# A change to a kernel

A Trainium2 kernel in raw Bass. Each change is traced through the code before it is run; then its result is given, and at the end why.

## The inputs

From the reference program:

~~~python
kernel_name = 'mk_prb_d4_jaxref_r8_6cdce6'
~~~

The reference program's inputs, by name, type and shape:

~~~text
L0_attn_x: float32 [2, 512, 256]
L0_attn_q_kernel: float32 [256, 256]
L0_attn_k_kernel: float32 [256, 64]
L0_attn_v_kernel: float32 [256, 64]
L0_attn_out_kernel: float32 [256, 256]
L0_ffn_router_w: float32 [256, 8]
L0_ffn_w1: float32 [8, 256, 512]
L0_ffn_v1: float32 [8, 256, 512]
L0_ffn_w2: float32 [8, 512, 256]
L1_attn_wq: float32 [256, 256]
L1_attn_bq: float32 [256]
L1_attn_wk: float32 [256, 256]
L1_attn_bk: float32 [256]
L1_attn_wv: float32 [256, 256]
L1_attn_bv: float32 [256]
L1_attn_wo: float32 [256, 256]
L1_attn_bo: float32 [256]
L1_ffn_SU_ug: float32 [256]
L1_ffn_SU_dp: float32 [1024]
L1_ffn_Wscale_ug: float32 [2048]
L1_ffn_Wscale_dp: float32 [256]
L1_ffn_W_up: float32 [1024, 256]
L1_ffn_W_gate: float32 [1024, 256]
L1_ffn_W_down: float32 [256, 1024]
L2_attn_Wq: float32 [256, 256]
L2_attn_bq: float32 [256]
L2_attn_Wk: float32 [256, 256]
L2_attn_bk: float32 [256]
L2_attn_Wv: float32 [256, 256]
L2_attn_bv: float32 [256]
L2_attn_Wo: float32 [256, 256]
L2_attn_bo: float32 [256]
L2_ffn_Wg: float32 [8, 256]
L2_ffn_W1: float32 [8, 128, 256]
L2_ffn_W2: float32 [8, 256, 128]
L2_ffn_W3: float32 [8, 128, 256]
L2_ffn_bias: float32 [8]
L3_attn_W_qkvz: float32 [256, 12288]
L3_attn_W_ba: float32 [256, 64]
L3_attn_conv_kernel: float32 [4, 1, 8192]
L3_attn_A_log: float32 [32]
L3_attn_dt_bias: float32 [32]
L3_attn_norm_weight: float32 [128]
L3_attn_W_out: float32 [4096, 256]
L3_ffn_lut: float32 [16]
L3_ffn_gate_idx: int32 [688, 256]
L3_ffn_up_idx: int32 [688, 256]
L3_ffn_down_idx: int32 [256, 688]
~~~

## The kernel

This version passes the check below. Parts that the changes do not touch are left out, as marked.

~~~python
from contextlib import ExitStack
import numpy as np
import concourse.bass as bass
from concourse import mybir
F32 = mybir.dt.float32
I32 = mybir.dt.int32
U32 = mybir.dt.uint32
ALU = mybir.AluOpType
ACT = mybir.ActivationFunctionType
AX = mybir.AxisListType
P = 128
B, T, C = 2, 512, 256
N = B * T
KC = C // P
TT = N // P
NH, HD = 16, 16
HP = 32
HG = P // HP
NG = NH // HG
# ... lines 20 to 37 left out
    def buf(self, name, shape, dtype=F32):
        return self.ctx.enter_context(self.nc.sbuf_tensor(f"{self.name}_{name}", shape, dtype))
# ... lines 40 to 42 left out
def layer_norm(nc, name, ps, x, xn, mean_of, ident, ahead=None):
    with Stage(nc, name) as s:
        square = s.buf("square", [P, KC, N])
# ... lines 46 to 48 left out
        var_ready, std_ready, rstd_ready, spread, normed = (
            s.sem("var_ready"), s.sem("std_ready"), s.sem("rstd_ready"), s.sem("spread"), s.sem("normed"))
        eps_ready = s.sem("eps_ready")
        ST = T // P
        with nc.Block() as block:
# ... lines 54 to 59 left out
            def _(pe):
# ... lines 61 to 72 left out
                for b in range(B):
                    pe.wait_ge(rstd_ready, b + 1)
                    for q in range(ST):
                        tt = b * ST + q
# ... lines 77 to 80 left out
            def _(dve):
# ... lines 82 to 92 left out
                for b in range(B):
                    dve.wait_ge(spread, b + 1)
                    dve.wait_ge(squared, KC * (b + 1))
                    for k in range(KC):
                        part = slice(b * T, (b + 1) * T)
                        dve.tensor_tensor(xn[:, k, part], xn[:, k, part], ps[:, 2 * B + b, :],
                                          ALU.mult).then_inc(normed, 1)
# ... lines 100 to 118 left out
    def __init__(self, s, d, weights, first, entries, buf=None):
        self.weights, self.first, self.d = weights, first, d
        buf = buf or s.buf
# ... lines 122 to 137 left out
        part = slice(q * LOOKED // 4, (q + 1) * LOOKED // 4)
# ... lines 139 to 144 left out
class Routing:
# ... lines 146 to 159 left out
        self.pick, self.part = s.buf("pick", [P, TOP, TT, E_ALL]), s.buf("part", [P, TOP, TT, E_ALL])
# ... lines 161 to 202 left out
        for tt in range(TT):
# ... lines 204 to 207 left out
    def turn_rows(self, pe, ps, bank, xn, ident, p):
        if p >= 2:
            pe.wait_ge(self.row_ready, p - 1)
        for tt in (2 * p, 2 * p + 1):
            for k in range(KC):
                at = tt % 2 * C + k * P
# ... lines 214 to 229 left out
    def take_rows(self, act, ps, bank, p):
        act.wait_ge(self.rows_psum, p + 1)
        of = ps[:, bank, :].rearrange("p (t c) -> p t c", c=C)
        act.activation(self.row[:, :, 2 * p:2 * p + 2, 0:C], of.unsqueeze(1).broadcast_to([P, TOP, 2, C]),
                       ACT.Copy).then_inc(self.row_ready, 1)
# ... lines 235 to 246 left out
        for tt in range(TT):
# ... lines 248 to 250 left out
        for tt in range(TT):
# ... lines 252 to 321 left out
    def scatter(self, pool, tt):
# ... lines 323 to 327 left out
        for k in range(TOP):
            pool.indirect_dma_start(self.rows, bass.IndirectOffsetOnAxis(self.slots[:, k, tt:tt + 1], 0),
                                    self.row[:, k, tt, :], None).then_inc(self.scattered, 16)
# ... lines 331 to 334 left out
def rope_and_experts(nc, whole, ps, d, x, xn, ident, looked_up):
    with Stage(nc, "a0") as s:
        route = Routing(nc, s, whole, d, "f0", False)
        rows = route.rows
        FF = 512
        FT = FF // P
# ... lines 341 to 343 left out
        def at(name, shape, kb, dtype=F32):
# ... lines 345 to 347 left out
        rope, square = at("rope", [P, 2, T], 8), at("square", [P, 4, T], 12)
# ... lines 349 to 361 left out
        gated, gt = at("gated", [P, 2, FF], 139.5), at("gt", [P, 2, FT, P], 143.5)
# ... lines 363 to 387 left out
        ST = T // P
# ... lines 389 to 411 left out
        with nc.Block() as block:
            @block.sync
            def _(sp):
# ... lines 415 to 425 left out
                PARTS = ((0, "f0_w1", KC), (KC * FF, "f0_w3", KC), (2 * KC * FF, "f0_w2", FT))
                def load_part(e, j):
                    first, name, parts = PARTS[j]
# ... lines 429 to 645 left out
            def _(act):
# ... lines 647 to 652 left out
                for t in range(NT):
                    kind, b, g = tile(t)
                    act.wait_ge(proj_ready, t + 1)
                    act.activation(qk[:, b * NG + g, kind, :], ps[:, t % 3, :], ACT.Copy).then_inc(raw_ready, 1)
                    if t >= NG and g == 0:
                        act.wait_ge(summed, t // NG)
                    act.activation(square[:, g, :], ps[:, t % 3, :], ACT.Square).then_inc(sq_ready, 1)
# ... lines 660 to 672 left out
                def take_x(i):
# ... lines 674 to 676 left out
                    act.activation(xt[:, i % 2, :, :].rearrange("p k t -> p (k t)"),
                                   ps[:, XT, 0:C], ACT.Copy).then_inc(xt_ready, 1)
                def silu(i):
                    act.wait_ge(h_psum, i + 1)
                    if i >= 2:
                        act.wait_ge(gated_ready, i - 1)
                    act.activation(act_h[:, i % 2, :], ps[:, H1 + i % 2, :], ACT.Silu).then_inc(silu_ready, 1)
                def take_gated(i):
# ... lines 685 to 687 left out
                    act.activation(gt[:, i % 2, :, :].rearrange("p f t -> p (f t)"), ps[:, GT, :],
                                   ACT.Copy).then_inc(gt_ready, 1)
# ... lines 690 to 706 left out
            def _(pool):
                def add_squares(r):
                    pool.wait_ge(sq_ready, NG * r + 2)
                    pool.tensor_tensor(square[:, 0, :], square[:, 0, :], square[:, 1, :], ALU.add).then_inc(half_summed, 1)
                    pool.wait_ge(sq_ready, NG * r + 4)
                    pool.tensor_tensor(square[:, 2, :], square[:, 2, :], square[:, 3, :], ALU.add).then_inc(half_summed, 1)
# ... lines 713 to 715 left out
                    pool.tensor_tensor(squares[:, :], square[:, 0, :], square[:, 2, :], ALU.add).then_inc(summed, 1)
# ... lines 717 to 733 left out
                for tt in range(TT):
                    pool.wait_ge(probs_used, HG * (4 + 3 * tt))
# ... lines 736 to 744 left out
            def _(dve):
# ... lines 746 to 751 left out
                for b in range(B):
                    for g in range(NG):
                        first = (b * NG + g) * ST
                        of = ps[:, V_BANK, b * 256:(b + 1) * 256].rearrange("p (s g e) -> p s g e", s=ST, g=NG)
                        cp = dve.tensor_copy(values[:, first:first + ST, 0:HD], of[:, :, g, :])
                cp.then_inc(values_ready, 1)
# ... lines 758 to 799 left out
                def add_out(b, m):
                    dve.wait_ge(out_ready, b * KC + m + 1)
                    part = x[:, m, b * T:(b + 1) * T]
                    dve.tensor_tensor(part, part, ps[:, OUT_BANK[b * KC + m], :], ALU.add).then_inc(added, 1)
# ... lines 804 to 832 left out
def alibi_attention(nc, ps, d, x, xn, norm, then):
    with Stage(nc, "a1") as s:
# ... lines 835 to 874 left out
        ST = T // P
        UNITS = 2 * ST
        NI = B * NG
        ALL_UNITS = NI * UNITS
        SETS, RING = 3, 6
        Q_BANK, K_BANK = 6, 7
        TOP_ROW = HD + 2
# ... lines 882 to 885 left out
        with nc.Block() as block:
# ... lines 887 to 892 left out
            def _(pe):
# ... lines 894 to 911 left out
                def project_v(t):
# ... lines 913 to 915 left out
                    for half in range(2):
                        tt = 2 * t + half
# ... lines 918 to 1022 left out
            def _(act):
# ... lines 1024 to 1031 left out
                def take_top(i):
# ... lines 1033 to 1035 left out
                    act.activation(top_rows[:, i % 2, :], ps[:, Q_BANK, :], ACT.Copy).then_inc(top_taken, 1)
                def take_v(t):
# ... lines 1038 to 1040 left out
                    act.activation(values[:, 2 * t:2 * t + 2, :, 0:HD],
                                   ps[:, K_BANK, :].rearrange("p (t h e) -> p t h e", t=2, h=NH),
                                   ACT.Copy).then_inc(v_taken, 1)
# ... lines 1044 to 1055 left out
                def copy_mixed(i):
# ... lines 1057 to 1059 left out
                    act.activation(mixed[:, i % 2, :], ps[:, Q_BANK + i % 2, :], ACT.Copy).then_inc(mixed_ready, 1)
# ... lines 1061 to 1104 left out
            def _(dve):
# ... lines 1106 to 1108 left out
                def row_top(n):
# ... lines 1110 to 1113 left out
                    at = 2 * half * HP + TOP_ROW
# ... lines 1115 to 1128 left out
                for n in range(ALL_UNITS):
                    i, kt, half = pair(n)
                    dve.wait_ge(score_psum, n + 1)
                    at = ps[:, banks(ALL_UNITS + n), 0:P]
# ... lines 1133 to 1148 left out
def linear_and_experts(nc, whole, ps, d, x, xn, ident, norm, rows):
    with Stage(nc, "a2") as s:
# ... lines 1151 to 1153 left out
        FF = 128
# ... lines 1155 to 1168 left out
        XS, DEEP = 6, 3
        xs, xt = s.buf("xs", [P, XS, ROW]), s.buf("xt", [P, DEEP, KC, P])
        act_h, gated, gt = s.buf("act_h", [P, 2, FF]), s.buf("gated", [P, DEEP, FF]), s.buf("gt", [P, DEEP, P])
# ... lines 1172 to 1187 left out
        RING, ROW_BANK, ROUTE_BANK = 5, 5, 7
# ... lines 1189 to 1193 left out
        with nc.Block() as block:
# ... lines 1195 to 1217 left out
            def _(pe):
# ... lines 1219 to 1263 left out
                def turn_gated(i):
# ... lines 1265 to 1269 left out
                    pe.transpose(ps[:, GT[i % 2], 0:P], gated[:, i % DEEP, :], ident[:, :]).then_inc(gt_psum, 1)
# ... lines 1271 to 1300 left out
                def turn_sums(b):
                    for m in range(KC):
                        for q in range(TT // B):
                            tt = b * TT // B + q
                            pe.wait_ge(both_added, tt // 2 + 1)
# ... lines 1306 to 1313 left out
            def _(act):
# ... lines 1315 to 1319 left out
                for t in range(NT):
                    kind, m, b = tile(t)
                    act.wait_ge(proj_ready, t + 1)
                    at = ps[:, t % RING, :]
# ... lines 1324 to 1327 left out
                    act.activation(expo[:, n, :], at, ACT.Exp, bias=bias[:, kind, m:m + 1]).then_inc(exp_ready, 1)
                    act.activation(relu[:, n, :], at, ACT.Relu, bias=bias[:, kind, m:m + 1]).then_inc(relu_ready, 1)
                    n += 1
                def take_x(i):
# ... lines 1332 to 1334 left out
                    act.activation(xt[:, i % DEEP, :, :].rearrange("p k t -> p (k t)"), ps[:, XT[i % 2], 0:C],
                                   ACT.Copy).then_inc(xt_ready, 1)
                def silu(i):
                    act.wait_ge(h_psum, i + 1)
                    if i >= 2:
                        act.wait_ge(gated_ready, i - 1)
                    act.activation(act_h[:, i % 2, :], ps[:, H[i % 2], 0:FF], ACT.Silu).then_inc(silu_ready, 1)
# ... lines 1342 to 1357 left out
            def _(pool):
# ... lines 1359 to 1362 left out
                for tt in range(TT):
                    for k in range(TOP):
                        pool.indirect_dma_start(got[:, k, tt, :], None, y_dram, bass.IndirectOffsetOnAxis(
                            route.slots[:, k, tt:tt + 1], 0)).then_inc(got_loaded[tt // 2], 16)
# ... lines 1367 to 1431 left out
class HadamardWeights:
    INTER = 1024
    def __init__(self, s, d):
        FT = self.INTER // P
# ... lines 1436 to 1446 left out
        for to, of in ((self.su_ug, "f1_su_ug"), (self.had, "hadamard"), (self.su_dp, "f1_su_dp"),
                       (self.sc_up, "f1_sc_up"), (self.sc_gate, "f1_sc_gate"), (self.sc_dp, "f1_sc_dp")):
            sp.dma_start(to[:, :], d[of]).then_inc(self.small, 16)
        sp.dma_start(self.raw[:, :, :], d["f1_w_down"].rearrange("(f p) n -> p f n", p=P)).then_inc(self.down_loaded, 16)
        for to, of in ((self.gate, "f1_w_gate"), (self.up, "f1_w_up")):
# ... lines 1452 to 1454 left out
        for n, (of, to) in enumerate(((self.raw, self.mid), (self.mid, self.raw), (self.raw, self.mid))):
# ... lines 1456 to 1462 left out
def hadamard_layer(nc, s, ps, d, x, xn, looked_up, weights):
    INTER = 1024
    FT = INTER // P
# ... lines 1466 to 1472 left out
    act_h, gated = s.buf("act_h", [P, 2, T]), s.buf("gated", [P, 4, T])
# ... lines 1474 to 1480 left out
    with nc.Block() as block:
# ... lines 1482 to 1522 left out
        def _(act):
            for q in range(4):
                act.wait_ge(w_psum, q + 1)
                act.activation(w_down[:, 2 * q:2 * q + 2, :].rearrange("p f n -> p (f n)"), ps[:, 4 + q, :],
                               ACT.Copy, scale=1.0 / 32).then_inc(w_ready, 1)
# ... lines 1528 to 1537 left out
        def _(dve):
# ... lines 1539 to 1548 left out
            for t in range(TILES):
# ... lines 1550 to 1553 left out
                dve.scalar_tensor_tensor(gated[:, t % 4, :], ps[:, 2 + t % 2, :], sc_both[:, f:f + 1],
# ... lines 1555 to 1563 left out
KH, VPK = 16, 2
VH = KH * VPK
TAPS = 4
CH = T // P
PR = B * VPK
def delta_and_looked_up(nc, ps, d, x, xn, norm, looked_up):
    K_G, K_NBETA, K_BETA, K_NEG, K_LEFT, K_END, K_GC = range(7)
# ... lines 1571 to 1576 stand in the diff
    NB = P // SB
    Q4 = [slice(k * HP, (k + 1) * HP) for k in range(4)]
    FIRST, SECOND = slice(0, P // 2), slice(P // 2, P)
# ... lines 1580 to 1583 left out
    with Stage(nc, "a3") as s:
# ... lines 1585 to 1622 left out
        zs = s.buf("zs", [P, 2, TT, VPK * P])
        low, decay, grown = (s.buf(n, [P, PR, P]) for n in ("low", "decay", "grown"))
        gc_turned, gc_rows = s.buf("gc_turned", [P, 2, P]), s.buf("gc_rows", [P, 2, PR, P])
        v0, v0_off = s.buf("v0", [P, 3, PR, P]), s.buf("v0_off", [P, 3, PR, HP])
# ... lines 1627 to 1635 stand in the diff
        act_h = [of[:, :, :].rearrange("p r t -> p (r t)") for of in (sq, out_t)]
        f_gated = [of[:, :, :].rearrange("p r t -> p (r t)") for of in (xf, xnorm, state, rest)]
# ... lines 1638 to 1643 left out
        (filled_raw, cleared) = sems("filled_raw", "cleared")
# ... lines 1645 to 1658 left out
        (zh_ready, th_ready, wc_psum, wc_ready, c_psum, inv_ready) = sems(
            "zh_ready", "th_ready", "wc_psum", "wc_ready", "c_psum", "inv_ready")
        (ks_psum, rest_ready, x_psum, vnew_ready, o_psum, ds_psum, state_ready) = sems(
            "ks_psum", "rest_ready", "x_psum", "vnew_ready", "o_psum", "ds_psum", "state_ready")
        (xf_ready, sq_ready, var_ready, rstd_ready, xnorm_ready, ot_psum, ot_ready, y_psum, added) = sems(
# ... lines 1664 to 1669 left out
        BG, BK, BT, BO, BW, BZ, BH, BR = range(8)
# ... lines 1671 to 1678 left out
        def bank(n):
            return ps[:, n, :].rearrange("p (r t) -> p r t", r=PR)
        def narrow(n):
            return ps[:, n, 0:PR * HP].rearrange("p (r t) -> p r t", r=PR)
        def upper(n):
            return ps[:, n, PR * P // 2:].rearrange("p (r t) -> p r t", r=PR)
        def lower(n):
            return ps[:, n, 0:PR * P // 2].rearrange("p (r t) -> p r t", r=PR)
        def gate(kind, w, r):
            tt, vh = r // VPK * CH + w % CH, w // CH * VPK + r % VPK
# ... lines 1689 to 1691 left out
        def made(w):
            return 0 <= w < W
# ... lines 1694 to 1708 left out
        with nc.Block() as block:
            @block.sync
            def _(sp):
# ... lines 1712 to 1719 left out
                def spread(w):
                    sp.wait_ge(v0_ready, PR * (w + 1))
                    sp.dma_start(v_dram[w % 2, 0:P * PR * P].rearrange("(p r c) -> p r c", p=P, r=PR),
                                 v0[:, w % 3, :, :]).then_inc(v0_stored, 16)
                    if w >= 1:
                        sp.wait_ge(off_loaded, 64 * w)
                    for k in range(4):
                        of = slice(k * HP, k * HP + SB)
                        sp.dma_start(v0_off[of, w % 3, :, SB:],
                                     v0[of, w % 3, :, k * HP + SB:(k + 1) * HP]).then_inc(off_loaded, 16)
# ... lines 1730 to 1756 left out
                for w in range(-2, W):
# ... lines 1758 to 1763 left out
                        load_qkv(sp, h + 2)
# ... lines 1765 to 1771 stand in the diff
                        load_gates(w + 3)
# ... lines 1773 to 1776 left out
                for c in range(CH):
                    sp.wait_ge(added, W - CH + c + 1)
# ... lines 1779 to 1784 left out
            def _(pe):
# ... lines 1786 to 1793 left out
                def project_z(g, n, to):
# ... lines 1795 to 1801 stand in the diff
                                           start=k == 0, stop=k == KC - 1)
                    mm.then_inc(z_ready, 1)
                def part(w, n):
                    parts = parts_of(w)
                    if n >= len(parts):
                        return
                    if n % 2 == 0:
                        at = bg_parts.index(parts[n])
                        if at:
                            wait_part(pe, bg_parts[at - 1])
                    elif n == 1:
                        pe.wait_ge(v0_ready, PR * (w + 3))
                        pe.wait_ge(at_ready, w + 3)
                    else:
                        wait_part(pe, parts[n - 2])
                    g, t = parts[n]
                    if t < 8:
                        project(g, t, (BG, BK)[n % 2])
                    else:
                        project_z(g, t - 8, (BG, BK)[n % 2])
# ... lines 1822 to 1848 left out
                def join_a(w):
# ... lines 1850 to 1853 left out
                    for r in range(PR):
                        for q in Q4:
                            mm = pe.matmul(narrow(BW)[q, r, :], v0_off[q, w % 3, r, :], t_wide[q, 1, r, :],
                                           start=True, stop=True)
                    mm.then_inc(wa_psum, 1)
# ... lines 1859 to 1865 stand in the diff
                            pe.matmul(bank(BZ)[q, r, q], wa[q, r, :], t_wide[q, 0, r, :], start=True, stop=True)
                    for r in range(PR):
                        for k in range(3):
                            q, at_col = Q4[k], Q4[k % 2]
                            mm = pe.matmul(lower(BH)[q, r, at_col], t_wide[q, 0, r, :], wa[q, r, :],
                                           start=True, stop=True)
                    mm.then_inc(a_psum, 1)
                def join_b(w):
                    pe.wait_ge(tb_ready, w + 1)
                    for r in range(PR):
                        for k in (0, 2):
                            mm = pe.matmul(narrow(BW)[Q4[k + 1], r, :], v0[Q4[k], w % 3, r, Q4[k + 1]],
                                           tb[Q4[k], r, :], start=True, stop=True)
                    mm.then_inc(wb_psum, 1)
                def close_b(w):
                    pe.wait_ge(wb_ready, w + 1)
                    pe.wait_ge(za_ready, w + 1)
                    for r in range(PR):
                        for k in (0, 2):
                            pe.matmul(bank(BZ)[Q4[k], r, Q4[k + 1]], wb[Q4[k + 1], r, :], za[Q4[k + 1], r, :],
                                      start=True, stop=True)
# ... lines 1887 to 1905 stand in the diff
                    if w % CH == 0:
                        return
                    pe.wait_ge(state_ready, PR * grown_before(w))
                    for b in range(B):
                        mm = pe.matmul(bank(BR)[:, VPK * b:VPK * (b + 1), :], chunk(w, 1, b),
                                       state[:, VPK * b:VPK * (b + 1), :], start=True, stop=True)
                    mm.then_inc(ks_psum, 1)
                def solve(w):
                    if w % CH == 0:
                        pe.wait_ge(vrow_ready, w + 1)
                    else:
                        pe.wait_ge(rest_ready, PR * grown_before(w))
                    pe.wait_ge(inv_ready, w + 1)
                    for r in range(PR):
                        right = v_row[:, w % 4, r, :] if w % CH == 0 else rest[:, r, :]
# ... lines 1921 to 1926 stand in the diff
                        return
# ... lines 1928 to 1939 stand in the diff
                    if w % CH == CH - 1:
                        return
                    pe.wait_ge(vnew_ready, PR * (w + 1))
                    for r in range(PR):
                        mm = pe.matmul(bank(BR)[:, r, :], k_row[:, w % 4, r, :], v_new[:, r, :],
                                       start=True, stop=True)
                    mm.then_inc(ds_psum, 1)
                def turn_out(w):
                    if (w + 1) % CH == CH - 1:
                        pe.wait_ge(vnew_ready, PR * (w + 2))
                    elif w + 1 < W:
                        pe.wait_ge(state_ready, PR * grown_before(w + 2))
                    pe.wait_ge(xnorm_ready, w + 1)
                    for r in range(PR):
                        mm = pe.transpose(bank(BR)[:, r, :], xnorm[:, r, :], ident[:, :])
                    mm.then_inc(ot_psum, 1)
                def project_out(w):
                    if w % CH == 0:
                        pe.wait_ge(wo_loaded, 16 * (w // CH + 1))
                    pe.wait_ge(ot_ready, w + 1)
                    if w >= 1:
                        pe.wait_ge(added, w)
                    if w + 1 < W:
                        pe.wait_ge(xf_ready, w + 2)
                    for m in range(KC):
                        for v in range(VPK):
                            mm = pe.matmul(bank(BO)[:, B * m:B * (m + 1), :], w_out[:, v, m * P:(m + 1) * P],
                                           out_t[:, v::VPK, :], start=v == 0, stop=v == VPK - 1)
                    mm.then_inc(y_psum, 1)
# ... lines 1969 to 2054 left out
                for t in range(WF, F_TILES):
                    f_raise(t)
                    if t > WF:
# ... lines 2058 to 2100 stand in the diff
                    mt, b = order(g)[t // B], t % B
                    act.wait_ge(proj_ready, 8 * g + t + 1)
                    if g >= 1:
                        act.wait_ge(conv_ready, 4 * g - 3 + t // B if g >= 2 else 4)
# ... lines 2105 to 2111 stand in the diff
                    act.wait_ge(conv_ready, 4 * g + i + 1)
                    act.activation(qkv[:, g % 2, mt, :, :], qkv[:, g % 2, mt, :, :], ACT.Silu).then_inc(qkv_ready, 1)
                def part(w, n):
                    parts = parts_of(w)
                    if n < len(parts):
                        g, t = parts[n]
                        if t < 8:
                            copy_raw(g, t, (BG, BK)[n % 2])
                        else:
                            silu_z(g, t - 8, (BG, BK)[n % 2])
# ... lines 2122 to 2129 left out
                def make_values(w):
                    act.wait_ge(vrow_psum, w + 1)
                    act.activation(v_row[:, w % 4, :, :], bank(BT), ACT.Copy).then_inc(vrow_ready, 1)
                def make_keys(w):
                    act.wait_ge(krow_psum, w + 1)
                    for r in range(PR):
                        act.activation(k_row[:, w % 4, r, :], bank(BT)[:, r // VPK, :], ACT.Copy,
                                       scale=gate(K_LEFT, w, r)).then_inc(krow_ready, 1)
                def copy_tb(w):
                    act.wait_ge(a_psum, w + 1)
                    act.activation(tb[0:3 * HP, :, :], lower(BH)[0:3 * HP, :, 0:HP], ACT.Copy).then_inc(tb_ready, 1)
                def copy_wb(w):
                    act.wait_ge(wb_psum, w + 1)
# ... lines 2143 to 2155 stand in the diff
                        act.activation(v_new[:, r, :], bank(BR)[:, r, :], ACT.Copy,
                                       scale=gate(K_BETA, w, r)).then_inc(vnew_ready, 1)
                def square(w):
                    act.wait_ge(xf_ready, w + 1)
                    if w >= 1:
                        act.wait_ge(var_ready, w)
                    for r in range(PR):
                        act.activation(sq[:, r, :], xf[:, r, :], ACT.Square,
                                       accum_out=sums[:, r:r + 1]).then_inc(sq_ready, 1)
                def copy_out(w):
                    act.wait_ge(ot_psum, w + 1)
                    if w >= 1:
                        act.wait_ge(y_psum, w)
                    act.activation(out_t[:, :, :], bank(BR), ACT.Copy, scale=nw[:, 0:1]).then_inc(ot_ready, 1)
# ... lines 2170 to 2194 left out
                silu(0, 1)
# ... lines 2196 to 2200 left out
                silu(0, 2)
                f_silu(2)
                silu(0, 3)
# ... lines 2204 to 2216 left out
                for n in range(4):
# ... lines 2218 to 2230 stand in the diff
                    if made(w + 2):
                        make_values(w + 2)
                    if silus:
                        silu(w // CH + 1, 0)
# ... lines 2235 to 2257 stand in the diff
            @block.gpsimd
            def _(pool):
# ... lines 2260 to 2262 left out
                def root(w):
                    pool.wait_ge(var_ready, w + 1)
                    if w >= 1:
                        pool.wait_ge(xnorm_ready, w)
                    pool.tensor_tensor(rstd[:, :], var[:, :], half[:, :], ALU.pow).then_inc(rstd_ready, 1)
                def normed(w):
                    pool.wait_ge(rstd_ready, w + 1)
                    if w >= 1:
                        pool.wait_ge(ot_psum, w)
                    pool.tensor_tensor(xnorm[:, :, :], xf[:, :, :],
                                       rstd[:, :].unsqueeze(2).broadcast_to([P, PR, P]), ALU.mult
                                       ).then_inc(xnorm_ready, 1)
                def substitute(w):
# ... lines 2276 to 2292 left out
                                           ALU.add).then_inc(sub_step, 1)
# ... lines 2294 to 2305 stand in the diff
                    mt = order(g)[i]
# ... lines 2307 to 2329 left out
                def make_at(w):
# ... lines 2331 to 2337 stand in the diff
                    dve.wait_ge(kq_ready, w + 1)
                    dve.wait_ge(decay_ready, w + 1)
                    for r in range(PR):
                        dve.scalar_tensor_tensor(v0[:, w % 3, r, :], bank(BK)[:, 2 * (r // VPK) + 1, :], gate(K_NBETA, w, r),
                                                 decay[:, r, :], ALU.mult, ALU.mult).then_inc(v0_ready, 1)
# ... lines 2343 to 2349 stand in the diff
                def widen(w):
# ... lines 2351 to 2356 left out
                def close_wa(w):
                    dve.wait_ge(wa_psum, w + 1)
                    dve.tensor_tensor(wa[:, :, :], narrow(BW), ident32[:, :].unsqueeze(1).broadcast_to([P, PR, HP]),
                                      ALU.add).then_inc(wa_ready, 1)
                def copy_za(w):
                    dve.wait_ge(a_psum, w + 1)
# ... lines 2363 to 2371 stand in the diff
                    dve.wait_ge(ks_psum, grown_before(w))
                    dve.wait_ge(vrow_ready, w + 1)
                    for r in range(PR):
                        dve.scalar_tensor_tensor(rest[:, r, :], bank(BR)[:, r, :], gate(K_NEG, w, r),
                                                 v_row[:, w % 4, r, :], ALU.mult, ALU.add).then_inc(rest_ready, 1)
                def gated(w):
                    dve.wait_ge(o_psum, w + 1)
                    if w % CH == 0:
                        dve.wait_ge(zs_ready, 4 * (w // CH) + 4)
                    if w >= 1:
                        dve.wait_ge(sq_ready, PR * w)
                        dve.wait_ge(xnorm_ready, w)
                    dve.scalar_tensor_tensor(xf[:, :, :].rearrange("p (b v) t -> p b (v t)", b=B),
                                             bank(BO).rearrange("p (b v) t -> p b (v t)", b=B), float(P) ** -0.5,
                                             zs[:, w // CH % 2, w % CH::CH, :], ALU.mult, ALU.mult).then_inc(xf_ready, 1)
                def carry(w):
                    if w % CH == CH - 1:
                        return
                    dve.wait_ge(ds_psum, grown_before(w + 1))
                    if w % CH == 0:
                        dve.tensor_copy(state[:, :, :], bank(BR)).then_inc(state_ready, PR)
                        return
                    for r in range(PR):
                        dve.scalar_tensor_tensor(state[:, r, :], state[:, r, :], gate(K_END, w, r),
                                                 bank(BR)[:, r, :], ALU.mult, ALU.add).then_inc(state_ready, 1)
                def reduce(w):
                    dve.wait_ge(sq_ready, PR * (w + 1))
                    if w >= 1:
                        dve.wait_ge(rstd_ready, w)
                    dve.tensor_scalar(var[:, :], sums[:, :], 1.0 / P, 1e-6, ALU.mult, ALU.add).then_inc(var_ready, 1)
                def add_out(w):
                    dve.wait_ge(y_psum, w + 1)
                    c = w % CH
                    part = x[:, :, :].rearrange("p m (b t) -> p m b t", b=B)[:, :, :, c * P:(c + 1) * P]
                    dve.tensor_tensor(part, part, ps[:, BO, :].rearrange("p (m b t) -> p m b t", m=KC, b=B),
                                      ALU.add).then_inc(added, 1)
# ... lines 2408 to 2420 left out
                def kind(k):
# ... lines 2422 to 2428 stand in the diff
                dve.tensor_tensor(z_a[:, :, :], ba[:, :, VH:], dt_bias[:, :].unsqueeze(1).broadcast_to([P, TT, VH]),
# ... lines 2430 to 2487 left out
                dve.wait_ge(gated_ready, F_TILES)
# ... lines 2489 to 2500 stand in the diff
                        widen(w)
# ... lines 2502 to 2505 left out
                    if made(w + 2):
# ... lines 2507 to 2531 stand in the diff
    out[:, :, :HD] = np.repeat(w.reshape(k, -1, HD), copies, axis=1)
# ... lines 2533 to 2539 left out
def _constants():
# ... lines 2541 to 2543 left out
    inv = (f(1.0) / (f(10000.0) ** frac)).astype(f)
    ang = np.arange(T, dtype=f)[:, None] * inv[None, :]
# ... lines 2546 to 2638 left out
        ps = s.ctx.enter_context(nc.psum_tensor("ps", [P, 8, BANK], F32))
# ... lines 2640 to 2673 left out
~~~

## The check

Each version is built for the chip and then run in the instruction-level simulator with its race detector on. The run must end, and the outputs must be finite and agree with the reference within bounds. A version can fail by a data race, a semaphore race, a deadlock, NaN or inf, wrong values, a read of memory that it has not written, or a refusal by the build. The simulator fills memory that was never written with NaN and refuses most reads of bytes that still belong to an earlier tile. The race detector takes semaphore waits and drains, with what follows from them, as order. Queue order serves between TensorE's matmuls and transposes, except in the row-tile case below; on another engine it does not order a compute instruction's write after an earlier compute instruction's read, whatever the distance. It also counts as data races, when nothing orders them, two engines on one PSUM bank and 32-partition quadrant, reads included; two matmuls from different row tiles of one tiling mode into one bank and quadrant; and two Pool instructions in which different Q7 cores both read or both write the same 16 partitions, the cores being counted from each operand's start partition. A wait on an engine's compute instruction covers its earlier compute instructions. Most reads of SBUF or PSUM bytes last written under another tensor's name are refused, padding included.

## Change 1, to the kernel above

~~~diff
--- before.py
+++ after.py
@@ -1571,6 +1571,7 @@
     KINDS = 7
     ORDER = (0, 2, 3, 1)
     FIRST_ORDER = (1, 0, 2, 3)
+    Z_ORDER = (0, 2, 1, 3)
     F_TILES = WF * B
     W = CH * KH
     SB = 16
@@ -1627,9 +1628,10 @@
         l16, z16, term = s.buf("l16", [HP, 2, SB * SB]), s.buf("z16", [HP, 2, 2, SB * SB]), s.buf("term", [HP, SB, SB])
         t_narrow, t_wide = s.buf("t_narrow", [P, 2, PR, SB]), s.buf("t_wide", [P, 2, PR, HP])
         wa, wb, za, tb = (s.buf(n, [P, PR, HP]) for n in ("wa", "wb", "za", "tb"))
-        wc, z_half, t_half = (s.buf(n, [P, PR, P // 2]) for n in ("wc", "z_half", "t_half"))
+        corner = s.buf("corner", [P, PR, P // 2])
         inv = s.buf("inv", [P, 2, PR, P])
-        at, qg, v_row, k_row = (s.buf(n, [P, 4, PR, P]) for n in ("at", "qg", "v_row", "k_row"))
+        at, qg = (s.buf(n, [P, 5, PR, P]) for n in ("at", "qg"))
+        v_row, k_row = (s.buf(n, [P, 4, PR, P]) for n in ("v_row", "k_row"))
         state, rest, v_new = (s.buf(n, [P, PR, P]) for n in ("state", "rest", "v_new"))
         xf, sq, xnorm, out_t = (s.buf(n, [P, PR, P]) for n in ("xf", "sq", "xnorm", "out_t"))
         sums, var, rstd = s.buf("sums", [P, PR]), s.buf("var", [P, PR]), s.buf("rstd", [P, PR])
@@ -1765,7 +1767,7 @@
                     if c == 2 and 2 <= h + 2 < KH:
                         sp.wait_ge(z_ready, 4 * (h + 2))
                         load_z(sp, h + 2)
-                    if c == 2 and h >= 1:
+                    if c == 3 and 1 <= h:
                         sp.wait_ge(y_psum, CH * h)
                         load_out(sp, h)
                     if made(w + 3):
@@ -1795,7 +1797,7 @@
                     if n == 0:
                         pe.wait_ge(wz_loaded, 16 * g + 16)
                     for i in range(2):
-                        tt = 2 * n + i
+                        tt = 2 * Z_ORDER[n] + i
                         for k in range(KC):
                             mm = pe.matmul(ps[:, to, i * 256:(i + 1) * 256],
                                            xn[:, k, tt * P:(tt + 1) * P], w_z[:, k, :],
@@ -1859,7 +1861,7 @@
                 def close_a(w):
                     pe.wait_ge(wa_ready, w + 1)
                     if w >= 1:
-                        pe.wait_ge(inv_ready, w)
+                        pe.wait_ge(zh_ready, w)
                         pe.wait_ge(th_ready, w)
                     for r in range(PR):
                         for q in Q4:
@@ -1887,19 +1889,25 @@
                         mm = pe.matmul(lower(BH)[Q4[1], r, Q4[0]], za[Q4[1], r, :], wb[Q4[1], r, :],
                                        start=True, stop=True)
                     mm.then_inc(b_psum, 1)
-                def join_c(w):
-                    pe.wait_ge(th_ready, w + 1)
+                def join_and_close_c(w):
+                    if made(w):
+                        pe.wait_ge(th_ready, w + 1)
+                    if made(w - 1):
+                        pe.wait_ge(wc_ready, w)
+                        pe.wait_ge(zh_ready, w)
+                    if made(w - 2):
+                        pe.wait_ge(inv_ready, w - 1)
                     for r in range(PR):
-                        mm = pe.matmul(upper(BW)[SECOND, r, :], v0[FIRST, w % 3, r, SECOND], t_half[FIRST, r, :],
-                                       start=True, stop=True)
-                    mm.then_inc(wc_psum, 1)
-                def close_c(w):
-                    pe.wait_ge(wc_ready, w + 1)
-                    pe.wait_ge(zh_ready, w + 1)
-                    for r in range(PR):
-                        mm = pe.matmul(bank(BZ)[FIRST, r, SECOND], wc[SECOND, r, :], z_half[SECOND, r, :],
-                                       start=True, stop=True)
-                    mm.then_inc(c_psum, 1)
+                        if made(w):
+                            begun = pe.matmul(upper(BW)[SECOND, r, :], v0[FIRST, w % 3, r, SECOND],
+                                              corner[FIRST, r, :], start=True, stop=True)
+                        if made(w - 1):
+                            closed = pe.matmul(upper(BW)[FIRST, r, :], corner[SECOND, r, :],
+                                               inv[SECOND, (w - 1) % 2, r, SECOND], start=True, stop=True)
+                    if made(w):
+                        begun.then_inc(wc_psum, 1)
+                    if made(w - 1):
+                        closed.then_inc(c_psum, 1)
                 def recall(w):
                     if w >= 2:
                         pe.wait_ge(ot_ready, w - 1)
@@ -1921,6 +1929,8 @@
                         mm = pe.matmul(bank(BR)[:, r, :], inv[:, w % 2, r, :], right, start=True, stop=True)
                     mm.then_inc(x_psum, 1)
                 def ask(w):
+                    if w == 1:
+                        pe.wait_ge(xf_ready, 1)
                     if w >= 2:
                         pe.wait_ge(added, w - 1)
                     if w % CH == 0:
@@ -1928,12 +1938,12 @@
                     pe.wait_ge(state_ready, PR * grown_before(w))
                     pe.wait_ge(qg_ready, w + 1)
                     for r in range(PR):
-                        pe.matmul(bank(BO)[:, r, :], qg[:, w % 4, r, :], state[:, r, :], start=r == 0, stop=False)
+                        pe.matmul(bank(BO)[:, r, :], qg[:, w % 5, r, :], state[:, r, :], start=r == 0, stop=False)
                 def answer(w):
                     pe.wait_ge(vnew_ready, PR * (w + 1))
                     pe.wait_ge(at_ready, w + 1)
                     for r in range(PR):
-                        mm = pe.matmul(bank(BO)[:, r, :], at[:, w % 4, r, :], v_new[:, r, :],
+                        mm = pe.matmul(bank(BO)[:, r, :], at[:, w % 5, r, :], v_new[:, r, :],
                                        start=w % CH == 0 and r == 0, stop=r == PR - 1)
                     mm.then_inc(o_psum, 1)
                 def grow_state(w):
@@ -2058,43 +2068,43 @@
                         f_lower(t - 1)
                 f_lower(F_TILES - 1)
                 pe.wait_ge(cleared, 2)
-                for w in range(W + 2):
-                    if made(w - 1):
-                        recall(w - 1)
+                for w in range(W + 3):
+                    if made(w - 2):
+                        recall(w - 2)
                     if made(w + 2):
                         make_scores(w + 2)
-                    if made(w - 1):
-                        ask(w - 1)
+                    if made(w - 2):
+                        ask(w - 2)
                     if made(w + 2):
                         turn_values(w + 2)
-                    if made(w - 1):
-                        solve(w - 1)
+                    if made(w - 2):
+                        solve(w - 2)
+                    if w == W:
+                        join_and_close_c(w)
                     part(w, 0)
                     if made(w):
                         join_a(w)
-                    if made(w - 1):
-                        grow_state(w - 1)
+                    if made(w - 2):
+                        grow_state(w - 2)
                     if made(w):
                         close_a(w)
-                    if made(w - 1):
-                        answer(w - 1)
+                    if made(w - 2):
+                        answer(w - 2)
                     if made(w):
                         join_b(w)
                     part(w, 1)
                     if made(w):
                         close_b(w)
-                    if made(w - 2):
-                        turn_out(w - 2)
+                    if made(w - 3):
+                        turn_out(w - 3)
                     part(w, 2)
                     if made(w + 2):
                         turn_keys(w + 2)
                     if made(w):
-                        join_c(w)
-                    if made(w - 2):
-                        project_out(w - 2)
+                        join_and_close_c(w)
+                    if made(w - 3):
+                        project_out(w - 3)
                     part(w, 3)
-                    if made(w):
-                        close_c(w)
             @block.scalar
             def _(act):
                 def copy_raw(g, t, of):
@@ -2105,7 +2115,10 @@
                     act.activation(raw[:, mt, b, TAPS - 1:], ps[:, of, :], ACT.Copy).then_inc(raw_ready, 1)
                 def silu_z(g, n, of):
                     act.wait_ge(z_ready, 4 * g + n + 1)
-                    act.activation(zs[:, g % 2, 2 * n:2 * n + 2, :].rearrange("p t n -> p (t n)"),
+                    if g >= 2 and n >= 2:
+                        act.wait_ge(xf_ready, CH * (g - 1))
+                    first = 2 * Z_ORDER[n]
+                    act.activation(zs[:, g % 2, first:first + 2, :].rearrange("p t n -> p (t n)"),
                                    ps[:, of, :], ACT.Silu).then_inc(zs_ready, 1)
                 def silu(g, i):
                     mt = order(g)[i]
@@ -2143,13 +2156,16 @@
                     act.activation(wb[:, :, :], narrow(BW), ACT.Copy).then_inc(wb_ready, 1)
                 def copy_half(w):
                     act.wait_ge(b_psum, w + 1)
-                    act.activation(t_half[FIRST, :, :], lower(BH)[FIRST, :, :], ACT.Copy).then_inc(th_ready, 1)
+                    act.activation(corner[FIRST, :, :], lower(BH)[FIRST, :, :], ACT.Copy).then_inc(th_ready, 1)
                 def copy_wc(w):
                     act.wait_ge(wc_psum, w + 1)
-                    act.activation(wc[SECOND, :, :], upper(BW)[SECOND, :, :], ACT.Copy).then_inc(wc_ready, 1)
-                def copy_whole(w):
+                    if w >= 1:
+                        act.wait_ge(c_psum, w)
+                    act.activation(corner[SECOND, :, :], upper(BW)[SECOND, :, :], ACT.Copy).then_inc(wc_ready, 1)
+                def copy_closed(w):
                     act.wait_ge(c_psum, w + 1)
-                    act.activation(inv[:, w % 2, :, :], bank(BZ), ACT.Copy).then_inc(inv_ready, 1)
+                    act.activation(inv[FIRST, w % 2, :, SECOND], upper(BW)[FIRST, :, :],
+                                   ACT.Copy).then_inc(inv_ready, 1)
                 def new_values(w):
                     act.wait_ge(x_psum, w + 1)
                     for r in range(PR):
@@ -2218,13 +2234,13 @@
                     silu_z(0, n, PROJ[n % 3])
                 for t in range(WF, F_TILES):
                     f_silu(t)
-                for w in range(W + 2):
+                for w in range(W + 3):
                     silus = parts_of(w) if w % CH == 1 else []
                     if made(w + 2):
                         make_decay(w + 2)
                         grow(w + 2)
-                    if made(w - 1):
-                        new_values(w - 1)
+                    if made(w - 2):
+                        new_values(w - 2)
                     part(w, 0)
                     if made(w):
                         copy_tb(w)
@@ -2235,23 +2251,25 @@
                     if made(w):
                         copy_wb(w)
                     part(w, 1)
+                    if w == W:
+                        copy_closed(w - 1)
                     if made(w):
                         copy_half(w)
+                    if made(w - 3):
+                        copy_out(w - 3)
                     if made(w - 2):
-                        copy_out(w - 2)
-                    if made(w - 1):
-                        square(w - 1)
+                        square(w - 2)
                     if silus:
                         silu(w // CH + 1, 1)
+                    part(w, 2)
+                    if silus:
+                        silu(w // CH + 1, 2)
                     if made(w):
                         copy_wc(w)
-                    if silus:
-                        silu(w // CH + 1, 2)
-                    part(w, 2)
+                    if made(w) and made(w - 1):
+                        copy_closed(w - 1)
                     if silus:
                         silu(w // CH + 1, 3)
-                    if made(w):
-                        copy_whole(w)
                     part(w, 3)
                     if made(w + 2):
                         make_keys(w + 2)
@@ -2294,12 +2312,12 @@
                     pool.wait_ge(sub_step, steps * (w + 1))
                     pool.tensor_copy(z16[:, w % 2, 1, :].rearrange("p (i c) -> p i c", i=SB),
                                      z16[:, w % 2, 0, :].rearrange("p (c i) -> p i c", c=SB)).then_inc(sub_done, 1)
-                for w in range(-2, W + 1):
+                for w in range(-2, W + 2):
                     if made(w + 2):
                         substitute(w + 2)
-                    if made(w - 1):
-                        root(w - 1)
-                        normed(w - 1)
+                    if made(w - 2):
+                        root(w - 2)
+                        normed(w - 2)
             @block.vector
             def _(dve):
                 def convolve(g, i, j):
@@ -2331,7 +2349,7 @@
                     dve.wait_ge(kq_ready, w + 1)
                     dve.wait_ge(decay_ready, w + 1)
                     dve.tensor_tensor(
-                        at[:, w % 4, :, :].rearrange("p (b v) t -> p b v t", b=B),
+                        at[:, w % 5, :, :].rearrange("p (b v) t -> p b v t", b=B),
                         bank(BK)[:, 0::2, :].unsqueeze(2).broadcast_to([P, B, VPK, P]),
                         decay[:, :, :].rearrange("p (b v) t -> p b v t", b=B), ALU.mult).then_inc(at_ready, 1)
                 def make_v0(w):
@@ -2343,7 +2361,7 @@
                 def make_qg(w):
                     dve.wait_ge(grown_ready, w + 1)
                     dve.tensor_tensor(
-                        qg[:, w % 4, :, :].rearrange("p (b v) t -> p b v t", b=B),
+                        qg[:, w % 5, :, :].rearrange("p (b v) t -> p b v t", b=B),
                         qkv[:, w // CH % 2, 0, :, w % CH * P:(w % CH + 1) * P].unsqueeze(2).broadcast_to(
                             [P, B, VPK, P]),
                         grown[:, :, :].rearrange("p (b v) t -> p b v t", b=B), ALU.mult).then_inc(qg_ready, 1)
@@ -2363,9 +2381,13 @@
                     for k in (1, 3):
                         cp = dve.tensor_copy(za[Q4[k], :, :], bank(BZ)[Q4[k], :, Q4[k]])
                     cp.then_inc(za_ready, 1)
-                def copy_z_half(w):
+                def copy_halves(w):
                     dve.wait_ge(b_psum, w + 1)
-                    dve.tensor_copy(z_half[SECOND, :, :], bank(BZ)[SECOND, :, SECOND]).then_inc(zh_ready, 1)
+                    if w >= 2:
+                        dve.wait_ge(x_psum, w - 1)
+                    for of in (SECOND, FIRST):
+                        cp = dve.tensor_copy(inv[of, w % 2, :, of], bank(BZ)[of, :, of])
+                    cp.then_inc(zh_ready, 1)
                 def make_right(w):
                     if w % CH == 0:
                         return
@@ -2422,7 +2444,8 @@
                     return gates[:, k * TT:(k + 1) * TT, :]
                 dve.memset(raw[:, :, :, 0:TAPS - 1], 0.0).then_inc(filled_raw, 1)
                 dve.memset(v0_off[:, :, :, :], 0.0).then_inc(filled_raw, 1)
-                dve.wait_ge(filled_raw, 2)
+                dve.memset(inv[SECOND, :, :, FIRST], 0.0).then_inc(filled_raw, 1)
+                dve.wait_ge(filled_raw, 3)
                 dve.wait_ge(small, SMALL * 16)
                 dve.wait_ge(ba_ready, 1)
                 ba = ps[:, 0, :].rearrange("p (t n) -> p t n", t=TT)
@@ -2489,12 +2512,12 @@
                 for n in (BZ, BH):
                     dve.memset(ps[:, n, :], 0.0).then_inc(cleared, 1)
                 f_add(1)
-                for w in range(W + 2):
+                for w in range(W + 3):
                     late = w % CH == 2
                     if made(w + 2):
                         make_low(w + 2)
-                    if made(w - 1):
-                        make_right(w - 1)
+                    if made(w - 2):
+                        make_right(w - 2)
                     if made(w + 2):
                         make_v0(w + 2)
                     if made(w):
@@ -2507,25 +2530,25 @@
                         make_qg(w + 2)
                     if made(w):
                         copy_za(w)
-                    if made(w - 1):
-                        carry(w - 1)
-                        gated(w - 1)
+                    if made(w - 2):
+                        carry(w - 2)
+                        gated(w - 2)
                     conv(w, 0)
                     if late:
                         conv(w, 1)
                         conv(w, 2)
                     if made(w):
-                        copy_z_half(w)
+                        copy_halves(w)
                     if not late:
                         conv(w, 1)
                         conv(w, 2)
                         conv(w, 3)
-                    if made(w - 1):
-                        reduce(w - 1)
+                    if made(w - 2):
+                        reduce(w - 2)
                     if late:
                         conv(w, 3)
-                    if made(w - 2):
-                        add_out(w - 2)
+                    if made(w - 3):
+                        add_out(w - 3)
 def _heads_padded(w, copies=1):
     k = w.shape[0]
     out = np.zeros((k, w.shape[1] // HD * copies, HP), np.float32)
~~~

### Trace

1. Hunks in order.
- `Z_ORDER = (0, 2, 1, 3)` is added.
- Buffers: `wc`, `z_half`, `t_half` become one `corner` [P, PR, 64]. `at` and `qg` grow from 4 to 5 slots, while `v_row` and `k_row` stay at 4.
- SP: `load_out` moves from c==2 to c==3.
- PE: `project_z` uses Z_ORDER, and `close_a` waits on `zh_ready`. `join_c` and `close_c` merge, with the close one trip later into `upper(BW)[FIRST]`. `ask` gains an `xf_ready` wait, and the slots become %5. The recurrence stages move from w-1 to w-2, and the output stages from w-2 to w-3.
- ACT: `silu_z` gains a wait, `copy_whole` becomes `copy_closed`, and `copy_wc` and part 2 are reordered.
- Pool and DVE: the same shifts, `copy_halves`, and a memset of `inv[SECOND, :, :, FIRST]`.

2. Space. The corner change is 3072 B down to 1024 B per partition. The two extra slots add 2048 B each. The net is +2048 B. The other buffers are partly left out, so the total cannot be formed.

3. Is every block of `inv[w % 2]` filled? `copy_halves` writes [FIRST, FIRST] and [SECOND, SECOND]. `copy_closed` writes [FIRST, SECOND], and the memset zeroes [SECOND, FIRST] in both slots once. Inside the copied halves, PE writes the diagonal `BZ[q, r, q]` blocks and the Q0/Q1 and Q2/Q3 blocks. The rest stays zero from the `cleared` memset. The product is still `wc` transposed times the SECOND block of z. Both operands sit on partitions 64-127, and the output is 64x64 on partitions 0-63, so the operands are legal. The values match the old version.

4. Counts of the merged step.
- w=0: it waits `th_ready` 1 and raises `wc_psum` to 1.
- w=1: it waits `th_ready` 2, `wc_ready` 1 and `zh_ready` 1, and raises `wc_psum` to 2 and `c_psum` to 1.
- w=W=64: only the close runs. It waits `wc_ready` 64, `zh_ready` 64 and `inv_ready` 63, and gives `c_psum` 64.

ACT in trip w runs `copy_wc(w)`, which waits `c_psum` w, and then `copy_closed(w-1)`, with the same wait. In trip 64 `copy_closed(63)` stands alone. PE issues that close after `solve(62)`, whose `inv_ready` 63 comes from ACT trip 63. `solve(63)` in trip 65 waits `inv_ready` 64. No cycle appears.

5. Can `corner` be overwritten early? The FIRST half is rewritten by `copy_half(w+1)` after `b_psum` w+2, which PE raises after the step of w. The SECOND half is guarded by `act.wait_ge(c_psum, w)`. Both close.

6. Can `inv` be overwritten while read? `copy_halves(w)` waits `x_psum` w-1, raised by `solve(w-2)`, the last reader of that slot. The close of w-2 is earlier still on PE. `copy_closed(w)` waits `c_psum` w+1, which follows `solve(w-1)`. `solve(w)` sees the DVE halves because PE waited `zh_ready` before the close.

7. Bank BW. The old `close_c` waited `wc_ready` w+1 before the next `join_a`, and now the merged step waits only `wc_ready` w. Does `join_a(v)` write BW while ACT still reads it with `copy_wc(v-1)` or `copy_closed(v-2)`? In trip v, `solve(v-2)` comes first and waits `inv_ready` v-1. That is `copy_closed(v-2)`, which follows `copy_wc(v-1)` on ACT, so v>=2 closes. For v=1 there is no solve. DVE `make_v0(3)` waits `decay_ready` 4, issued by ACT after `copy_wc(0)`, and `widen(1)` follows `make_v0(3)`. `join_a(1)` needs that widened tile, though its own waits are in left-out lines. The 64-row halves of the merged step write different quadrants, so their row tiles do not share one. The Trainium skill's PSUM page puts collisions at bank by quadrant.

8. BZ and BH. `close_a(w)` waits `zh_ready` w and `th_ready` w. `copy_whole` is gone, so DVE is the only BZ reader and `zh_ready` covers it, `copy_za` included.

9. Ring depths with the extra lag.
- `at`, `qg`: trip w writes slot (w+2)%5, last used by w-3. PE read it in trip w-1, before `make_scores(w+2)`, whose `kq_ready` DVE awaits. Closed.
- `v_row`: `make_values(w+2)` overwrites the slot of w-2, which is read in the same trip. On ACT, `new_values(w-2)` stands before it and waits `x_psum` w-1. That covers `solve(w-2)` and, through `rest_ready`, `make_right(w-2)`. Closed.
- `k_row`: `make_keys(w+2)` waits for `turn_keys(w+2)`, which PE issues after `grow_state(w-2)`. Closed.
- `v0` with 3 slots: `begun` of w-1 is still the last reader, in trip w-1. The close reads no `v0`.

10. `qkv` is also read by `recall` through `chunk(w, 1, b)`, now in trip w+2. For w=4h+3 that is trip 4h+5. Does the k convolution of group h+2 write first? The convolution schedule is left out. ORDER ends with mt 1, and the `silu(w // CH + 1, 3)` call stands in trips with c==1, which fits the last convolution being in trip 4h+5. There DVE runs `make_right(4h+3)`, which waits `ks_psum`, before `conv(w, 0)`. The printed lines show no violation.

11. `zs`. `gated` for chunk c reads tt=c and c+4. Z_ORDER makes n=0,1 cover tt 0,1,4,5, so chunks 0 and 1, and n=2,3 cover chunks 2 and 3. With g=h+1, the n>=2 wait is `xf_ready` 4h, meaning `gated(4h-1)` in DVE trip 4h+1. For n<2 the readers end with `gated(4h-3)`, covered by ACT's `square(4h-3)` in trip 4h-1. If the z parts fall in c==1, part 2 comes after `square(4h-1)`, which needs the same count, so nothing stalls. A z part with n>=2 at c==0 would stall. `parts_of` is left out, while SP's `z_ready` wait at c==2 fits z at c==1. PE and ACT apply the same permutation.

12. `load_out`. `y_psum` 4h comes from `project_out(4h-1)` in PE trip 4h+2. SP loads at trip 4h+3, and `project_out(4h)` uses it at trip 4h+3. The last case is h=15, w=63, inside SP's range. No overwrite and no printed cycle.

13. BO and BR. `ask(1)` now waits `xf_ready` 1, so `gated(0)` has read BO. For later w, `added` w-1 lies after `gated(w-1)` on DVE. `turn_out(w-3)` waits on `new_values(w-2)` or `carry(w-2)`, both in the same trip and fed by earlier PE work. `project_out(w-3)` waits `xf_ready` w-1, that is `gated(w-2)`. The relative order is kept.

14. Loop ends. PE, ACT and DVE run to W+2, so w-3 reaches W-1. Pool runs to W+1, so w-2 reaches W-1. SP's last wait on `added`, for W, is met. `filled_raw` reaches 3 from DVE alone.

15. Weighing. No certain fault was found. The riskiest new access is `join_a` into BW beside ACT's later reads, closed by `pe.wait_ge(inv_ready, w + 1)` in `solve`. What remains is unseen: the convolution and parts schedules, and 2 KiB of space. The forecast is a pass.

Verdict before the run: it passes the check (chance of passing: 84 in 100).

### Result

The version passed the check. It also gave the right result on a Trainium2 chip.

## Why change 1 passed

A near version failed with a data race:

~~~text
PsumBankConflict: PSUM bank conflict (core 0): PE WRITE(ps) and the earlier DVE READ(ps) both use PSUM bank 3, partitions 0-31, and nothing orders them: the earlier instruction is DVE instruction #831 and engine PE is only synchronized with DVE instructions through #830.
[cut]
~~~

From that version to this one:

~~~diff
--- before.py
+++ after.py
@@ -1930,4 +1930,6 @@
                     mm.then_inc(x_psum, 1)
                 def ask(w):
+                    if w == 1:
+                        pe.wait_ge(xf_ready, 1)
                     if w >= 2:
                         pe.wait_ge(added, w - 1)
~~~

The weakest place is the first write of `ask(1)` into bank `BO`, which is 3 in `range(8)`. `gated(0)` on DVE reads that bank. `ask(1)` waits `state_ready`, but `carry(0)` raises it before `gated(0)` on the same engine, and `added` is waited only for `w >= 2`.

Before the change `close_c(1)` in trip 1 waited `zh_ready` 2. `copy_z_half(1)` follows `gated(0)` in DVE trip 1, so that wait covered the read. Now `gated(0)` runs in trip 2. The merged step of trip 2 waits only `zh_ready` 2, from `copy_halves(1)` in trip 1, and `close_a(3)` waits `zh_ready` 3 only after `ask(1)` in trip 3.

The new `pe.wait_ge(xf_ready, 1)` restores the order. The near version, without it, failed on bank 3: a PE write against DVE read #831, with PE synchronized through #830. Likely these are `ask(1)` against `gated(0)`, with `carry(0)` as #830. For `w >= 2`, `added` w-1 comes from `add_out(w-2)`, after `gated(w-1)` on DVE.

The message states the rule, and the Trainium skill's PSUM page agrees: two engines on one bank and quadrant need an order, reads included. The near version was not run on a chip.

The trace in hindsight. The forecast was right. Step 13 decided it: `ask(1)` waits `xf_ready` 1, so `gated(0)` has read `BO`, and later asks are covered by `added`. It did not say that the lag had removed the old cover by `zh_ready`, and step 15 named the `BW` reuse of step 7 as riskiest instead. Steps 10 and 11 rested on the unseen convolution and parts schedules, and step 7 on the left-out waits of `join_a` for its first trip. Step 9 named the last reader of `v0` without a closing line. The pass settles the 2048 B growth of step 2, which the build accepted, and for the simulator those schedules.

To carry over. When pipeline stages move by a trip and a late wait is moved or merged, recheck which reads it covered for other banks, above all in first trips where a guard such as `w >= 2` does not yet apply.
